# Deeper prefetch of the layer-1 weight chunks at start-up, with extra staging rooms in the replicated-embedding buffer

A Trainium2 kernel in raw Bass, reviewed for correctness before it was run.

## The reference

~~~python
import numpy as np
import jax
import jax.numpy as jnp
def _softmax(x, axis=-1):
    return jax.nn.softmax(x, axis=axis)
def _gelu(x):
    return jax.nn.gelu(x, approximate=True)
def _silu(x):
    return jax.nn.silu(x)
def _sigmoid(x):
    return jax.nn.sigmoid(x)
def _layernorm(x, axis=-1, eps=1e-05):
    m = jnp.mean(x, axis=axis, keepdims=True)
    v = jnp.var(x, axis=axis, keepdims=True)
    return (x - m) / jnp.sqrt(v + eps)
def _scatter_add(tgt, idx, src, axis=0):
    return tgt.at[idx].add(src)
def _segment_sum(src, seg, n):
    return jax.ops.segment_sum(src, seg, n)
kernel_name = 'mk_dlrm_tower_d1_rec_r8_1a0ced'
def setup_inputs(seed: int=0):
    np.random.seed(seed)
    _w = jnp.asarray
    def _rec_inputs():
        import jax
        import jax.numpy as jnp
        _tk = jax.random.key(seed)
        dense_ctx = jax.random.normal(jax.random.fold_in(_tk, 190), (512, 16), jnp.float32)
        ids = jnp.stack([jax.random.randint(jax.random.fold_in(_tk, 200 + f), (512,), 0, v, jnp.int32) for f, v in enumerate([125000, 1250, 12500, 1000, 1250, 1000, 1000, 1000, 1250, 125000, 1250, 1250, 1000, 1250, 125000, 12500, 125000, 125000, 1250, 1000, 1250, 12500, 12500, 12500, 1250, 1250, 1000, 12500, 1000, 1250, 125000, 125000, 1250, 1000, 1250, 1250, 1250, 1000, 1250, 1250])], axis=1)
        tbl_0 = 0.05 * jax.random.normal(jax.random.fold_in(_tk, 500 + 0), (125000, 32), jnp.float32)
        tbl_1 = 0.05 * jax.random.normal(jax.random.fold_in(_tk, 500 + 1), (1250, 32), jnp.float32)
        tbl_2 = 0.05 * jax.random.normal(jax.random.fold_in(_tk, 500 + 2), (12500, 32), jnp.float32)
        tbl_3 = 0.05 * jax.random.normal(jax.random.fold_in(_tk, 500 + 3), (1000, 32), jnp.float32)
        tbl_4 = 0.05 * jax.random.normal(jax.random.fold_in(_tk, 500 + 4), (1250, 32), jnp.float32)
        tbl_5 = 0.05 * jax.random.normal(jax.random.fold_in(_tk, 500 + 5), (1000, 32), jnp.float32)
        tbl_6 = 0.05 * jax.random.normal(jax.random.fold_in(_tk, 500 + 6), (1000, 32), jnp.float32)
        tbl_7 = 0.05 * jax.random.normal(jax.random.fold_in(_tk, 500 + 7), (1000, 32), jnp.float32)
        tbl_8 = 0.05 * jax.random.normal(jax.random.fold_in(_tk, 500 + 8), (1250, 32), jnp.float32)
        tbl_9 = 0.05 * jax.random.normal(jax.random.fold_in(_tk, 500 + 9), (125000, 32), jnp.float32)
        tbl_10 = 0.05 * jax.random.normal(jax.random.fold_in(_tk, 500 + 10), (1250, 32), jnp.float32)
        tbl_11 = 0.05 * jax.random.normal(jax.random.fold_in(_tk, 500 + 11), (1250, 32), jnp.float32)
        tbl_12 = 0.05 * jax.random.normal(jax.random.fold_in(_tk, 500 + 12), (1000, 32), jnp.float32)
        tbl_13 = 0.05 * jax.random.normal(jax.random.fold_in(_tk, 500 + 13), (1250, 32), jnp.float32)
        tbl_14 = 0.05 * jax.random.normal(jax.random.fold_in(_tk, 500 + 14), (125000, 32), jnp.float32)
        tbl_15 = 0.05 * jax.random.normal(jax.random.fold_in(_tk, 500 + 15), (12500, 32), jnp.float32)
        tbl_16 = 0.05 * jax.random.normal(jax.random.fold_in(_tk, 500 + 16), (125000, 32), jnp.float32)
        tbl_17 = 0.05 * jax.random.normal(jax.random.fold_in(_tk, 500 + 17), (125000, 32), jnp.float32)
        tbl_18 = 0.05 * jax.random.normal(jax.random.fold_in(_tk, 500 + 18), (1250, 32), jnp.float32)
        tbl_19 = 0.05 * jax.random.normal(jax.random.fold_in(_tk, 500 + 19), (1000, 32), jnp.float32)
        tbl_20 = 0.05 * jax.random.normal(jax.random.fold_in(_tk, 500 + 20), (1250, 32), jnp.float32)
        tbl_21 = 0.05 * jax.random.normal(jax.random.fold_in(_tk, 500 + 21), (12500, 32), jnp.float32)
        tbl_22 = 0.05 * jax.random.normal(jax.random.fold_in(_tk, 500 + 22), (12500, 32), jnp.float32)
        tbl_23 = 0.05 * jax.random.normal(jax.random.fold_in(_tk, 500 + 23), (12500, 32), jnp.float32)
        tbl_24 = 0.05 * jax.random.normal(jax.random.fold_in(_tk, 500 + 24), (1250, 32), jnp.float32)
        tbl_25 = 0.05 * jax.random.normal(jax.random.fold_in(_tk, 500 + 25), (1250, 32), jnp.float32)
        tbl_26 = 0.05 * jax.random.normal(jax.random.fold_in(_tk, 500 + 26), (1000, 32), jnp.float32)
        tbl_27 = 0.05 * jax.random.normal(jax.random.fold_in(_tk, 500 + 27), (12500, 32), jnp.float32)
        tbl_28 = 0.05 * jax.random.normal(jax.random.fold_in(_tk, 500 + 28), (1000, 32), jnp.float32)
        tbl_29 = 0.05 * jax.random.normal(jax.random.fold_in(_tk, 500 + 29), (1250, 32), jnp.float32)
        tbl_30 = 0.05 * jax.random.normal(jax.random.fold_in(_tk, 500 + 30), (125000, 32), jnp.float32)
        tbl_31 = 0.05 * jax.random.normal(jax.random.fold_in(_tk, 500 + 31), (125000, 32), jnp.float32)
        tbl_32 = 0.05 * jax.random.normal(jax.random.fold_in(_tk, 500 + 32), (1250, 32), jnp.float32)
        tbl_33 = 0.05 * jax.random.normal(jax.random.fold_in(_tk, 500 + 33), (1000, 32), jnp.float32)
        tbl_34 = 0.05 * jax.random.normal(jax.random.fold_in(_tk, 500 + 34), (1250, 32), jnp.float32)
        tbl_35 = 0.05 * jax.random.normal(jax.random.fold_in(_tk, 500 + 35), (1250, 32), jnp.float32)
        tbl_36 = 0.05 * jax.random.normal(jax.random.fold_in(_tk, 500 + 36), (1250, 32), jnp.float32)
        tbl_37 = 0.05 * jax.random.normal(jax.random.fold_in(_tk, 500 + 37), (1000, 32), jnp.float32)
        tbl_38 = 0.05 * jax.random.normal(jax.random.fold_in(_tk, 500 + 38), (1250, 32), jnp.float32)
        tbl_39 = 0.05 * jax.random.normal(jax.random.fold_in(_tk, 500 + 39), (1250, 32), jnp.float32)
        _rk = jax.random.fold_in(_tk, 7)
        W_top1 = 0.049029 * jax.random.normal(jax.random.fold_in(_tk, 801), (416, 512), jnp.float32)
        W_top2 = 0.0441942 * jax.random.normal(jax.random.fold_in(_tk, 802), (512, 256), jnp.float32)
        W_top3 = 0.0625 * jax.random.normal(jax.random.fold_in(_tk, 803), (256, 1), jnp.float32)
        b_top1 = jnp.zeros((512,), jnp.float32)
        b_top2 = jnp.zeros((256,), jnp.float32)
        return (dense_ctx, ids, tbl_0, tbl_1, tbl_2, tbl_3, tbl_4, tbl_5, tbl_6, tbl_7, tbl_8, tbl_9, tbl_10, tbl_11, tbl_12, tbl_13, tbl_14, tbl_15, tbl_16, tbl_17, tbl_18, tbl_19, tbl_20, tbl_21, tbl_22, tbl_23, tbl_24, tbl_25, tbl_26, tbl_27, tbl_28, tbl_29, tbl_30, tbl_31, tbl_32, tbl_33, tbl_34, tbl_35, tbl_36, tbl_37, tbl_38, tbl_39, W_top1, b_top1, W_top2, b_top2, W_top3)
    dense_ctx, ids, tbl_0, tbl_1, tbl_2, tbl_3, tbl_4, tbl_5, tbl_6, tbl_7, tbl_8, tbl_9, tbl_10, tbl_11, tbl_12, tbl_13, tbl_14, tbl_15, tbl_16, tbl_17, tbl_18, tbl_19, tbl_20, tbl_21, tbl_22, tbl_23, tbl_24, tbl_25, tbl_26, tbl_27, tbl_28, tbl_29, tbl_30, tbl_31, tbl_32, tbl_33, tbl_34, tbl_35, tbl_36, tbl_37, tbl_38, tbl_39, W_top1, b_top1, W_top2, b_top2, W_top3 = _rec_inputs()
    def _L0_rec_setup():
        import jax, jax.numpy as jnp
        import numpy as np
        LAYER_SIZES = [200, 200, 200]
        key = jax.random.key(seed)
        ks = jax.random.split(key, 7)
        B, F, D = (256, 40, 32)
        field_nums = [F, 100, 100]
        inp = {'inputs': jax.random.normal(ks[0], (B, F, D), dtype=jnp.float32)}
        for i, size in enumerate(LAYER_SIZES):
            fan_in = field_nums[i] * F
            inp[f'W{i}'] = jax.random.normal(ks[1 + 2 * i], (size, fan_in), dtype=jnp.float32) * (1.0 / np.sqrt(fan_in))
            inp[f'b{i}'] = jnp.zeros((size,), dtype=jnp.float32)
        return inp
    _L0_rec_all = _L0_rec_setup()
    _L0_rec_in = {k: v for k, v in _L0_rec_all.items() if k in ('W0', 'b0', 'W1', 'b1', 'W2', 'b2')}
    del _L0_rec_all
    return {'dense_ctx': dense_ctx, 'ids': ids, 'tbl_0': tbl_0, 'tbl_1': tbl_1, 'tbl_2': tbl_2, 'tbl_3': tbl_3, 'tbl_4': tbl_4, 'tbl_5': tbl_5, 'tbl_6': tbl_6, 'tbl_7': tbl_7, 'tbl_8': tbl_8, 'tbl_9': tbl_9, 'tbl_10': tbl_10, 'tbl_11': tbl_11, 'tbl_12': tbl_12, 'tbl_13': tbl_13, 'tbl_14': tbl_14, 'tbl_15': tbl_15, 'tbl_16': tbl_16, 'tbl_17': tbl_17, 'tbl_18': tbl_18, 'tbl_19': tbl_19, 'tbl_20': tbl_20, 'tbl_21': tbl_21, 'tbl_22': tbl_22, 'tbl_23': tbl_23, 'tbl_24': tbl_24, 'tbl_25': tbl_25, 'tbl_26': tbl_26, 'tbl_27': tbl_27, 'tbl_28': tbl_28, 'tbl_29': tbl_29, 'tbl_30': tbl_30, 'tbl_31': tbl_31, 'tbl_32': tbl_32, 'tbl_33': tbl_33, 'tbl_34': tbl_34, 'tbl_35': tbl_35, 'tbl_36': tbl_36, 'tbl_37': tbl_37, 'tbl_38': tbl_38, 'tbl_39': tbl_39, 'W_top1': W_top1, 'b_top1': b_top1, 'W_top2': W_top2, 'b_top2': b_top2, 'W_top3': W_top3, 'L0_rec_W0': _L0_rec_in['W0'], 'L0_rec_b0': _L0_rec_in['b0'], 'L0_rec_W1': _L0_rec_in['W1'], 'L0_rec_b1': _L0_rec_in['b1'], 'L0_rec_W2': _L0_rec_in['W2'], 'L0_rec_b2': _L0_rec_in['b2']}
def reference(dense_ctx, ids, tbl_0, tbl_1, tbl_2, tbl_3, tbl_4, tbl_5, tbl_6, tbl_7, tbl_8, tbl_9, tbl_10, tbl_11, tbl_12, tbl_13, tbl_14, tbl_15, tbl_16, tbl_17, tbl_18, tbl_19, tbl_20, tbl_21, tbl_22, tbl_23, tbl_24, tbl_25, tbl_26, tbl_27, tbl_28, tbl_29, tbl_30, tbl_31, tbl_32, tbl_33, tbl_34, tbl_35, tbl_36, tbl_37, tbl_38, tbl_39, W_top1, b_top1, W_top2, b_top2, W_top3, L0_rec_W0, L0_rec_b0, L0_rec_W1, L0_rec_b1, L0_rec_W2, L0_rec_b2):
    import jax
    import jax.numpy as jnp
    def _L0_rec_ref(inputs, W0, b0, W1, b1, W2, b2):
        import jax, jax.numpy as jnp
        import numpy as np
        LAYER_SIZES = [200, 200, 200]
        params = [(W0, b0), (W1, b1), (W2, b2)]
        B, F, D = inputs.shape
        h = inputs
        outs = []
        n_layers = len(params)
        for i, (W, bias) in enumerate(params):
            x = jnp.einsum('bhd,bmd->bhmd', h, inputs).reshape(B, -1, D)
            y = jax.nn.relu(jnp.einsum('oi,bid->bod', W, x) + bias[None, :, None])
            if i != n_layers - 1:
                h, direct = jnp.split(y, 2, axis=1)
            else:
                direct = y
            outs.append(direct)
        result = jnp.concatenate(outs, axis=1)
        return result.sum(-1)
    e = jnp.stack([tbl_0[ids[:, 0]], tbl_1[ids[:, 1]], tbl_2[ids[:, 2]], tbl_3[ids[:, 3]], tbl_4[ids[:, 4]], tbl_5[ids[:, 5]], tbl_6[ids[:, 6]], tbl_7[ids[:, 7]], tbl_8[ids[:, 8]], tbl_9[ids[:, 9]], tbl_10[ids[:, 10]], tbl_11[ids[:, 11]], tbl_12[ids[:, 12]], tbl_13[ids[:, 13]], tbl_14[ids[:, 14]], tbl_15[ids[:, 15]], tbl_16[ids[:, 16]], tbl_17[ids[:, 17]], tbl_18[ids[:, 18]], tbl_19[ids[:, 19]], tbl_20[ids[:, 20]], tbl_21[ids[:, 21]], tbl_22[ids[:, 22]], tbl_23[ids[:, 23]], tbl_24[ids[:, 24]], tbl_25[ids[:, 25]], tbl_26[ids[:, 26]], tbl_27[ids[:, 27]], tbl_28[ids[:, 28]], tbl_29[ids[:, 29]], tbl_30[ids[:, 30]], tbl_31[ids[:, 31]], tbl_32[ids[:, 32]], tbl_33[ids[:, 33]], tbl_34[ids[:, 34]], tbl_35[ids[:, 35]], tbl_36[ids[:, 36]], tbl_37[ids[:, 37]], tbl_38[ids[:, 38]], tbl_39[ids[:, 39]]], axis=1)
    z = _L0_rec_ref(e, L0_rec_W0, L0_rec_b0, L0_rec_W1, L0_rec_b1, L0_rec_W2, L0_rec_b2)
    z = z.reshape(z.shape[0], -1)
    h = jnp.concatenate([z, dense_ctx], axis=1)
    h = jnp.maximum(h @ W_top1 + b_top1, 0.0)
    h = jnp.maximum(h @ W_top2 + b_top2, 0.0)
    y = h @ W_top3
    return y
_drawn_inputs = setup_inputs
def setup_inputs(seed=0):
    import zlib
    import numpy as np
    out = dict(_drawn_inputs(seed))
    spreads = {'b_top1': (0.0, 2.0),
     'b_top2': (0.0, 2.0),
     'L0_rec_b0': (0.0, 0.279),
     'L0_rec_b1': (0.0, 0.589),
     'L0_rec_b2': (0.0, 0.8)}
    factors = {'tbl_0': 8.0,
     'tbl_1': 8.0,
     'tbl_2': 8.0,
     'tbl_3': 8.0,
     'tbl_4': 8.0,
     'tbl_5': 8.0,
     'tbl_6': 8.0,
     'tbl_7': 8.0,
     'tbl_8': 8.0,
     'tbl_9': 8.0,
     'tbl_10': 8.0,
     'tbl_11': 8.0,
     'tbl_12': 8.0,
     'tbl_13': 8.0,
     'tbl_14': 8.0,
     'tbl_15': 8.0,
     'tbl_16': 8.0,
     'tbl_17': 8.0,
     'tbl_18': 8.0,
     'tbl_19': 8.0,
     'tbl_20': 8.0,
     'tbl_21': 8.0,
     'tbl_22': 8.0,
     'tbl_23': 8.0,
     'tbl_24': 8.0,
     'tbl_25': 8.0,
     'tbl_26': 8.0,
     'tbl_27': 8.0,
     'tbl_28': 8.0,
     'tbl_29': 8.0,
     'tbl_30': 8.0,
     'tbl_31': 8.0,
     'tbl_32': 8.0,
     'tbl_33': 8.0,
     'tbl_34': 8.0,
     'tbl_35': 8.0,
     'tbl_36': 8.0,
     'tbl_37': 8.0,
     'tbl_38': 8.0,
     'tbl_39': 8.0,
     'L0_rec_W0': 8.0,
     'L0_rec_W1': 8.0,
     'L0_rec_W2': 6.429,
     'dense_ctx': 8.0}
    for name, (base, spread) in spreads.items():
        noise = np.random.default_rng([zlib.crc32(name.encode()), seed]).standard_normal(out[name].shape)
        drawn = base * np.exp(spread * noise) if base else spread * noise
        out[name] = jnp.asarray(drawn.astype(out[name].dtype))
    for name, factor in factors.items():
        out[name] = (out[name] * factor).astype(out[name].dtype)
    return out
~~~

## The kernel before

This version passed the check below.

~~~python
from contextlib import ExitStack
import numpy as np
import concourse.bass as bass
from concourse import mybir
F32 = mybir.dt.float32
F32R = mybir.dt.float32r
I32 = mybir.dt.int32
ALU = mybir.AluOpType
ACT = mybir.ActivationFunctionType
P = 128
BATCH, FIELDS, DIM, DENSE = 512, 40, 32, 16
BLOCK_B = 16
COLS = BLOCK_B * DIM
BLOCKS = BATCH // BLOCK_B
HALF = 100
MAPS = 2 * HALF
DIST = 3
K0 = DIST * FIELDS
TILES0 = 7
K0_LAST = 2 * FIELDS + FIELDS // 2
PAIRS0 = (TILES0 + 1) // 2
WRAP = FIELDS // 2
ROWS_E = FIELDS + WRAP
GH, GM = 25, 5
K1 = GH * GM
HG, MG = HALF // GH, FIELDS // GM
SPREAD = [(0, 16), (16, GH - 16)]
TILES1 = HG * MG
PAIRS1 = TILES1 // 2
MP = MG // 2
PAIRS = PAIRS0 + 2 * PAIRS1
LEAD = PAIRS0 + PAIRS1
XBUF = 3
SBUFS = 3
assert PAIRS % XBUF == 0 and PAIRS % SBUFS == 0
GF = P // BLOCK_B
GATHERS = FIELDS // GF
WRITES = GATHERS + (WRAP + GF - 1) // GF
CHUNK = 4
CHUNKS = TILES1 // CHUNK
AHEAD = 3
PREP = [(1, _c) for _c in range(AHEAD)]
for _k in range(CHUNKS):
    PREP.append((2, _k))
    if _k + AHEAD < CHUNKS:
        PREP.append((1, _k + AHEAD))
STAGED = 3
ZC = 4
ZROWS = HALF + DENSE // ZC
EARLY = BATCH - BLOCK_B
H1T, H2T = 4, 2
TOP_LOADS = 6
def g1_bank(m):
    return (6, 7, 0, 1)[m]
def g2_bank(m):
    return (6, 7)[m]
OUT_BANK = 0
def build_tower(nc, ids, base, table, w0a, w0b, w1, w2, bias, wt1, bt1, wt2, bt2, wt3, dense, out, scratch):
    with ExitStack() as ctx:
        def sb(name, shape, dt=F32):
            return ctx.enter_context(nc.sbuf_tensor(name, shape, dt))
        def sem(name):
            return ctx.enter_context(nc.semaphore(name))
        wh = [sb("wh0", [P, TILES0, MAPS], F32R), sb("wh1", [P, TILES1, MAPS], F32R), sb("wh2", [P, TILES1, MAPS], F32R)]
        wl = [sb("wl0", [P, TILES0, MAPS], F32R), sb("wl1", [P, TILES1, MAPS], F32R), sb("wl2", [P, TILES1, MAPS], F32R)]
        x = sb("x", [P, XBUF, 2, COLS])
        xh = sb("xh", [P, SBUFS, 2, COLS], F32R)
        xl = sb("xl", [P, SBUFS, 2, COLS], F32R)
        e_rep = sb("e_rep", [P, MG, COLS])
        e_near = sb("e_near", [P, 1, COLS])
        e_far = sb("e_far", [P, TILES0, COLS])
        h_rep = [sb("h_rep1", [P, HG, COLS]), sb("h_rep2", [P, HG, COLS])]
        h = sb("h", [P, COLS])
        z = sb("z", [P, 4, BATCH])
        bias_sb = sb("bias_sb", [HALF, 6])
        ids_sb = sb("ids_sb", [P, BLOCKS * GATHERS], I32)
        base_sb = sb("base_sb", [P, GATHERS], I32)
        idx = sb("idx", [P, GATHERS], I32)
        rows = sb("rows", [P, GATHERS, DIM])
        bt1_sb = sb("bt1_sb", [P, H1T])
        bt2_sb = sb("bt2_sb", [P, H2T])
        wt3_sb = sb("wt3_sb", [P, H2T])
        ps = ctx.enter_context(nc.psum_tensor("ps", [P, 8, COLS], F32))
        w0a_st = h_rep[0][:, :, :].rearrange("p a n -> p (a n)")[:, 0:TILES0 * MAPS].rearrange("p (t o) -> p t o", o=MAPS)
        w0b_st = h_rep[1][:, :, :].rearrange("p a n -> p (a n)")[:, 0:TILES0 * MAPS].rearrange("p (t o) -> p t o", o=MAPS)
        w_st = [room.rearrange("p a n -> p (a n)")[:, 0:CHUNK * MAPS].rearrange("p (t o) -> p t o", o=MAPS)
                for room in (h_rep[1][:, 0:2, :], h_rep[1][:, 2:4, :], z[:, 2:4, :])]
        far = e_far[:, :, :].rearrange("p t n -> p (t n)")
        wt1_sb = far[0:ZROWS, 0:2048].rearrange("p (c n) -> p c n", c=ZC)
        wt2_sb = far[:, 2048:3072].rearrange("p (k n) -> p k n", k=H1T)
        g1 = [h_rep[0][:, m, :] for m in range(H1T)]
        g2 = [far[:, 3072:3584], e_near[:, 0, :]]
        y_sb = h[0:1, :]
        ids_loaded = sem("ids_loaded")
        idx_ready = sem("idx_ready")
        gathered = sem("gathered")
        gathered0 = [sem(f"gathered0_{c}") for c in range(GATHERS)]
        scratch_written = sem("scratch_written")
        scratch0_written = sem("scratch0_written")
        w0_loaded = sem("w0_loaded")
        w0_summed = sem("w0_summed")
        w_loaded = [sem(f"w_loaded{b}") for b in range(STAGED)]
        w_high = sem("w_high")
        w_low = sem("w_low")
        w2_low = sem("w2_low")
        bias_loaded = sem("bias_loaded")
        e0_loaded = [sem(f"e0_loaded{q}") for q in range(PAIRS0)]
        e_loaded = [sem(f"e_loaded{p}") for p in range(MP)]
        h_made = [sem("h_made1"), sem("h_made2")]
        h_loaded = [[sem(f"h_loaded{l}_{g}") for g in range(HG)] for l in (1, 2)]
        x_ready = sem("x_ready")
        xh_ready = sem("xh_ready")
        xl_ready = sem("xl_ready")
        x_used = sem("x_used")
        y_read = sem("y_read")
        top_loaded = sem("top_loaded")
        g1_sum = sem("g1_sum")
        g1_ready = sem("g1_ready")
        g2_sum = sem("g2_sum")
        g2_ready = sem("g2_ready")
        out_sum = sem("out_sum")
        y2_last = sem("y2_last")
        z_last = sem("z_last")
        out_ready = sem("out_ready")
        out_written = sem("out_written")
        def stage_tiles(layer, q):
            if layer == 0:
                return 2 * q, min(2, TILES0 - 2 * q), (K0 if 2 * q + 1 < TILES0 else K0_LAST)
            return 2 * q, 2, K1
        block = ctx.enter_context(nc.Block())
        def w_split(layer, c):
            return (w_low, 2 + c) if layer == 1 else (w2_low, 1 + c)
        def write_rows(eng, b, c, f0, top, written):
            n = min(GF, top - f0)
            eng.dma_start(scratch[bass.ds(b * ROWS_E + f0, n), :].rearrange("f (s d) -> (f s) d", d=DIM),
                          rows[0:n * BLOCK_B, c, :]).then_inc(written, 16)
        @block.gpsimd
        def _(pool):
            pool.wait_ge(ids_loaded, 32)
            target = pool.alloc_register("target")
            def gather(b, first=False):
                nc.gpsimd.tensor_tensor(idx[:, :], ids_sb[:, bass.ds(b * GATHERS, GATHERS)], base_sb[:, :],
                                        ALU.add).then_inc(idx_ready, 1)
                pool.reg_mov(target, b + 1)
                pool.wait_ge(ids_loaded, 32)
                pool.wait_ge(idx_ready, target)
                for c in range(GATHERS):
                    landed = gathered0[c] if first else gathered
                    pool.indirect_dma_start(rows[:, c, :], None, table,
                                            bass.IndirectOffsetOnAxis(ap=idx[:, c:c + 1], axis=0)).then_inc(landed, 16)
                if not first:
                    pool.wait_ge(gathered, b * (16 * GATHERS))
                    for c in range(GATHERS):
                        write_rows(pool, b, c, GF * c, FIELDS, scratch_written)
                        if GF * c < WRAP:
                            write_rows(pool, b, c, FIELDS + GF * c, ROWS_E, scratch_written)
                if first:
                    pool.wait_ge(scratch0_written, 16 * WRITES)
                else:
                    pool.wait_ge(scratch_written, b * (16 * WRITES))
            gather(0, first=True)
            gather(1)
            for c in range(CHUNKS):
                n = PREP.index((2, c))
                pool.wait_ge(w_high, n + 2)
                nc.gpsimd.tensor_tensor(wl[2][0:K1, c * CHUNK:(c + 1) * CHUNK, :], w_st[n % STAGED][0:K1],
                                        wh[2][0:K1, c * CHUNK:(c + 1) * CHUNK, :].bitcast(F32),
                                        ALU.subtract).then_inc(w2_low, 1)
            with pool.Fori(2, BLOCKS) as b:
                gather(b)
        @block.sync
        def _(sp):
            target = sp.alloc_register("target")
            def after(signal, count):
                if not isinstance(count, int):
                    sp.reg_mov(target, count)
                    count = target
                sp.wait_ge(bias_loaded, 16)
                sp.wait_ge(signal, count)
            def load_e0(b):
                if isinstance(b, int) and b == 0:
                    sp.wait_ge(scratch0_written, 16 * WRITES)
                else:
                    after(scratch_written, b * (16 * WRITES))
                for kk in range(DIST):
                    sp.dma_start(e_near[kk * FIELDS:(kk + 1) * FIELDS, 0, :],
                                 scratch[bass.ds(b * ROWS_E, FIELDS), :]).then_inc(e0_loaded[0], 16)
                for q in range(PAIRS0):
                    t, tiles, _ = stage_tiles(0, q)
                    for kk in range(DIST):
                        first = scratch[bass.ds(b * ROWS_E + (DIST * t + kk), FIELDS), :]
                        sp.dma_start(e_far[kk * FIELDS:(kk + 1) * FIELDS, t:t + tiles, :],
                                     bass.AP(first.tensor, first.offset, [[COLS, FIELDS], [DIST * COLS, tiles], [1, COLS]]))\
                          .then_inc(e0_loaded[q], 16)
            def load_e(b, p):
                for a in range(2):
                    j = 2 * p + a
                    sp.dma_start(e_rep[0:K1, j, :], scratch[bass.ds(b * ROWS_E + GM * j, GM), :].unsqueeze(0)
                                 .broadcast_to([GH, GM, COLS])).then_inc(e_loaded[p], 16)
            def load_h(layer, count):
                after(h_made[layer - 1], count)
                for g in range(HG):
                    for h0, hn in SPREAD:
                        sp.dma_start(h_rep[layer - 1][GM * h0:GM * (h0 + hn), g, :],
                                     h[GH * g + h0:GH * g + h0 + hn, :].unsqueeze(1)
                                     .broadcast_to([hn, GM, COLS])).then_inc(h_loaded[layer - 1][g], 16)
            sp.dma_start(w0a_st, w0a).then_inc(w0_loaded, 16)
            sp.dma_start(w0b_st, w0b).then_inc(w0_loaded, 16)
            sp.dma_start(bias_sb[:, :], bias).then_inc(bias_loaded, 16)
            for c in range(GATHERS):
                sp.wait_ge(gathered0[c], 16)
                write_rows(sp, 0, c, GF * c, FIELDS, scratch0_written)
            load_e0(0)
            def load_w(n):
                layer, c = PREP[n]
                if n < 2:
                    sp.wait_ge(w0_summed, 1)
                elif n >= STAGED:
                    sp.wait_ge(*w_split(*PREP[n - STAGED]))
                sp.dma_start(w_st[n % STAGED], (w1, w2)[layer - 1][:, c * CHUNK:(c + 1) * CHUNK, :]).then_inc(w_loaded[n % STAGED], 16)
            load_e(0, 0)
            for n in range(STAGED):
                load_w(n)
            load_h(1, 1)
            for n in range(STAGED, len(PREP)):
                if n % 3 == 1 and n // 3 < MP:
                    load_e(0, n // 3)
                load_w(n)
                if n == len(PREP) - 3:
                    sp.wait_ge(x_ready, PAIRS0)
                    load_e0(1)
            sp.wait_ge(*w_split(1, CHUNKS - 1))
            sp.wait_ge(*w_split(2, CHUNKS - 1))
            sp.dma_start(z[HALF:ZROWS, :, :], dense.rearrange("(p c) b -> p c b", c=ZC)).then_inc(top_loaded, 16)
            sp.dma_start(bt1_sb[:, :], bt1).then_inc(top_loaded, 16)
            sp.dma_start(bt2_sb[:, :], bt2).then_inc(top_loaded, 16)
            sp.dma_start(wt3_sb[:, :], wt3).then_inc(top_loaded, 16)
            def turn(i, last):
                at = i * PAIRS + LEAD
                after(x_ready, i * PAIRS + PAIRS0)
                load_h(2, i + 1)
                after(x_ready, at + PAIRS0)
                load_h(1, i + 2)
                if not last:
                    load_e0(i + 2)
                else:
                    sp.dma_start(wt1_sb, wt1).then_inc(top_loaded, 16)
                    sp.dma_start(wt2_sb, wt2.rearrange("(k p) n -> p k n", k=H1T)).then_inc(top_loaded, 16)
                for p in range(MP):
                    after(x_ready, at + (PAIRS0 + HG * (p + 1)))
                    load_e(i + 1, p)
            with sp.Fori(0, BLOCKS - 2) as i:
                turn(i, False)
            turn(BLOCKS - 2, True)
            sp.wait_ge(x_ready, PAIRS * (BLOCKS - 1) + PAIRS0)
            load_h(2, BLOCKS)
            sp.wait_ge(out_ready, 2)
            sp.dma_start(out, y_sb).then_inc(out_written, 16)
            sp.wait_ge(out_written, 16)
        @block.vector
        def _(dve):
            def multiply(layer, q, turn, s, b):
                t, tiles, k = stage_tiles(layer, q)
                n = turn * PAIRS + s
                if not isinstance(n, int) or n >= XBUF:
                    dve.wait_ge(xl_ready, n - (XBUF - 1))
                o = x[0:k, s % XBUF, 0:tiles, :]
                if layer == 0:
                    dve.wait_ge(e0_loaded[q], (b + 1) * (16 * DIST * (2 if q == 0 else 1)))
                    near = e_near[0:k, 0:1, :].broadcast_to([k, tiles, COLS])
                    far_ = e_far[0:k, t:t + tiles, :]
                    nc.vector.tensor_tensor(o, near, far_, ALU.mult).then_inc(x_ready, 1)
                    return
                p, g = q // HG, q % HG
                if p == 0:
                    dve.wait_ge(h_loaded[layer - 1][g], (b + 1) * (16 * len(SPREAD)))
                if g == 0 and layer == 1:
                    dve.wait_ge(e_loaded[p], (b + 1) * (2 * 16))
                nc.vector.tensor_tensor(o, h_rep[layer - 1][0:k, g:g + 1, :].broadcast_to([k, tiles, COLS]),
                                        e_rep[0:k, 2 * p:2 * p + 2, :], ALU.mult).then_inc(x_ready, 1)
            def low_part(layer, q, turn, s):
                t, tiles, k = stage_tiles(layer, q)
                n = turn * PAIRS + s
                dve.wait_ge(xh_ready, n + 1)
                if not isinstance(n, int) or n >= SBUFS:
                    dve.wait_ge(x_used, n - (SBUFS - 1))
                nc.vector.tensor_tensor(xl[0:k, s % SBUFS, 0:tiles, :], x[0:k, s % XBUF, 0:tiles, :],
                                        xh[0:k, s % SBUFS, 0:tiles, :].bitcast(F32), ALU.subtract).then_inc(xl_ready, 1)
            def w_low_part(c):
                if c < 0:
                    src, layer, t, tiles, k = w0a_st, 0, 0, TILES0, K0
                    dve.wait_ge(w_high, 1)
                else:
                    n = PREP.index((1, c))
                    src, layer, t, tiles, k = w_st[n % STAGED], 1, c * CHUNK, CHUNK, K1
                    dve.wait_ge(w_high, n + 2)
                nc.vector.tensor_tensor(wl[layer][0:k, t:t + tiles, :], src[0:k],
                                        wh[layer][0:k, t:t + tiles, :].bitcast(F32), ALU.subtract).then_inc(w_low, 1)
            dve.wait_ge(w0_loaded, 32)
            nc.vector.tensor_tensor(w0a_st[0:K0], w0a_st[0:K0], w0b_st[0:K0], ALU.add).then_inc(w0_summed, 1)
            w_low_part(-1)
            for q in range(PAIRS0):
                multiply(0, q, 0, q, 0)
                if q:
                    low_part(0, q - 1, 0, q - 1)
            low_part(0, PAIRS0 - 1, 0, PAIRS0 - 1)
            for c in range(AHEAD):
                w_low_part(c)
            for q in range(PAIRS1):
                multiply(1, q, 0, PAIRS0 + q, 0)
                if q:
                    low_part(1, q - 1, 0, PAIRS0 + q - 1)
                if q % 2 and q // 2 + AHEAD < CHUNKS:
                    w_low_part(q // 2 + AHEAD)
            ORDER = [(0, q, 1) for q in range(PAIRS0)] + [(2, q, 0) for q in range(PAIRS1)] + [(1, q, 1) for q in range(PAIRS1)]
            with dve.Fori(0, BLOCKS - 1) as i:
                for s, (layer, q, ahead) in enumerate(ORDER):
                    multiply(layer, q, i, LEAD + s, i + ahead)
                    before = ORDER[s - 1]
                    low_part(before[0], before[1], i, LEAD + s - 1)
            low_part(1, PAIRS1 - 1, BLOCKS - 1, LEAD - 1)
            for q in range(PAIRS1):
                multiply(2, q, BLOCKS - 1, LEAD + q, BLOCKS - 1)
                if q:
                    low_part(2, q - 1, BLOCKS - 1, LEAD + q - 1)
            low_part(2, PAIRS1 - 1, BLOCKS - 1, LEAD + PAIRS1 - 1)
            for part in range(2):
                dve.wait_ge(y2_last, part + 1)
                nc.vector.tensor_reduce(z[0:HALF, 2 + part, EARLY:BATCH],
                                        x[0:HALF, part, 0, :].rearrange("p (s d) -> p s d", d=DIM),
                                        mybir.AxisListType.X, ALU.add).then_inc(z_last, 1)
        @block.scalar
        def _(act):
            def high_part(layer, q, turn, s):
                t, tiles, k = stage_tiles(layer, q)
                n = turn * PAIRS + s
                act.wait_ge(x_ready, n + 1)
                if not isinstance(n, int) or n >= SBUFS:
                    act.wait_ge(x_used, n - (SBUFS - 1))
                nc.scalar.activation(xh[0:k, s % SBUFS, 0:tiles, :], x[0:k, s % XBUF, 0:tiles, :],
                                     ACT.Copy).then_inc(xh_ready, 1)
            def w_high_part(n):
                if n == 0:
                    src, layer, t, tiles, k = w0a_st, 0, 0, TILES0, K0
                    act.wait_ge(w0_summed, 1)
                else:
                    layer, c = PREP[n - 1]
                    src, t, tiles, k = w_st[(n - 1) % STAGED], c * CHUNK, CHUNK, K1
                    act.wait_ge(w_loaded[(n - 1) % STAGED], 16 * ((n - 1) // STAGED + 1))
                nc.scalar.activation(wh[layer][0:k, t:t + tiles, :], src[0:k], ACT.Copy).then_inc(w_high, 1)
            def hidden(layer, pairs):
                act.wait_ge(x_used, pairs)
                nc.scalar.activation(h[0:HALF, :], ps[0:HALF, 2 * layer, :], ACT.Relu,
                                     bias=bias_sb[:, 2 * layer:2 * layer + 1]).then_inc(h_made[layer], 1)
            def direct(layer, part, b, s, last=False):
                y = ps[0:HALF, 2 * layer + part, s * DIM:(s + 1) * DIM]
                c = layer if layer < 2 else 2 + part
                ins = nc.scalar.activation(y, y, ACT.Relu, bias=bias_sb[:, 2 * layer + part:2 * layer + part + 1],
                                           accum_out=z[0:HALF, c, bass.ds(b * BLOCK_B + s, 1)])
                if last:
                    ins.then_inc(y_read, 1)
            def directs(layer, parts, b):
                jobs = [(layer, part, b, s) for part in parts for s in range(BLOCK_B)]
                return [(*j, n == len(jobs) - 1) for n, j in enumerate(jobs)]
            act.dma_start(ids_sb[:, :], ids).then_inc(ids_loaded, 16)
            act.dma_start(base_sb[:, :], base).then_inc(ids_loaded, 16)
            w_high_part(0)
            for c in range(GATHERS):
                if GF * c < WRAP:
                    act.wait_ge(gathered0[c], 16)
                    write_rows(act, 0, c, FIELDS + GF * c, ROWS_E, scratch0_written)
            act.wait_ge(bias_loaded, 16)
            for q in range(PAIRS0):
                high_part(0, q, 0, q)
            for n in range(AHEAD):
                w_high_part(n + 1)
            hidden(0, PAIRS0)
            todo = directs(0, [1], 0)
            prepared = AHEAD + 1
            for q in range(PAIRS1):
                high_part(1, q, 0, PAIRS0 + q)
                if q % 2:
                    for _ in range(2):
                        if prepared <= len(PREP):
                            w_high_part(prepared)
                            prepared += 1
                direct(*todo.pop(0))
            def turn(i):
                ORDER = [(0, q) for q in range(PAIRS0)] + [(2, q) for q in range(PAIRS1)] + [(1, q) for q in range(PAIRS1)]
                todo = []
                for s, (layer, q) in enumerate(ORDER):
                    high_part(layer, q, i, LEAD + s)
                    if s == SBUFS - 1:
                        hidden(1, i * PAIRS + LEAD)
                        todo += directs(1, [1], i)
                    elif s == PAIRS0 + HG - 1:
                        hidden(0, i * PAIRS + (LEAD + PAIRS0))
                        todo += directs(0, [1], i + 1)
                    elif s == PAIRS0 + PAIRS1 + SBUFS - 1:
                        act.wait_ge(x_used, i * PAIRS + (LEAD + PAIRS0 + PAIRS1))
                        todo += directs(2, [0, 1], i)
                    else:
                        for _ in range(3):
                            if todo:
                                direct(*todo.pop(0))
                while todo:
                    direct(*todo.pop(0))
            with act.Fori(0, BLOCKS - 1) as i:
                turn(i)
            def hidden_top1(n, lo, hi):
                for m in range(H1T):
                    act.wait_ge(g1_sum, n * H1T + m + 1)
                    nc.scalar.activation(g1[m][:, lo:hi], ps[:, g1_bank(m), lo:hi], ACT.Relu,
                                         bias=bt1_sb[:, m:m + 1]).then_inc(g1_ready, 1)
            def hidden_top2(n, lo, hi):
                for m in range(H2T):
                    act.wait_ge(g2_sum, n * H2T + m + 1)
                    nc.scalar.activation(g2[m][:, lo:hi], ps[:, g2_bank(m), lo:hi], ACT.Relu,
                                         bias=bt2_sb[:, m:m + 1]).then_inc(g2_ready, 1)
            def output(n, lo, hi):
                act.wait_ge(out_sum, n + 1)
                nc.scalar.activation(y_sb[:, lo:hi], ps[0:1, OUT_BANK, lo:hi], ACT.Copy).then_inc(out_ready, 1)
            hidden(1, PAIRS * (BLOCKS - 1) + LEAD)
            hidden_top1(0, 0, EARLY)
            hidden_top2(0, 0, EARLY)
            todo = directs(1, [1], BLOCKS - 1)
            for q in range(PAIRS1):
                high_part(2, q, BLOCKS - 1, LEAD + q)
                if q == HG - 1:
                    output(0, 0, EARLY)
                if q >= HG:
                    for _ in range(2):
                        if todo:
                            direct(*todo.pop(0))
            for part in range(2):
                act.wait_ge(x_used, PAIRS * BLOCKS)
                nc.scalar.activation(x[0:HALF, part, 0, :], ps[0:HALF, 4 + part, :], ACT.Relu,
                                     bias=bias_sb[:, 4 + part:5 + part]).then_inc(y2_last, 1)
            hidden_top1(1, EARLY, BATCH)
            hidden_top2(1, EARLY, BATCH)
            output(1, EARLY, BATCH)
        @block.tensor
        def _(pe):
            def contract(layer, q, turn, at):
                n, s = turn * PAIRS + at, at % SBUFS
                t0, tiles, k_ = stage_tiles(layer, q)
                total = TILES0 if layer == 0 else TILES1
                def mm(half, w, xs, a, start, stop):
                    t = t0 + a
                    return nc.tensor.matmul(ps[0:HALF, 2 * layer + half, :], w[layer][0:k_, t, half * HALF:(half + 1) * HALF],
                                            xs[0:k_, s, a, :], start=start, stop=stop)
                pe.wait_ge(xh_ready, n + 1)
                for a in range(tiles):
                    for half in range(2):
                        mm(half, wh, xh, a, t0 + a == 0, False)
                        mm(half, wl, xh, a, False, False)
                pe.wait_ge(xl_ready, n + 1)
                for a in range(tiles):
                    for half in range(2):
                        last = mm(half, wh, xl, a, False, t0 + a == total - 1)
                last.then_inc(x_used, 1)
            pe.wait_ge(w_low, 1)
            for q in range(PAIRS0):
                contract(0, q, 0, q)
            for q in range(PAIRS1):
                if q % 2 == 0:
                    pe.wait_ge(*w_split(1, q // 2))
                contract(1, q, 0, PAIRS0 + q)
            pe.wait_ge(*w_split(2, CHUNKS - 1))
            with pe.Fori(0, BLOCKS - 1) as i:
                pe.wait_ge(y_read, i * 3 + 1)
                for q in range(PAIRS0):
                    contract(0, q, i, LEAD + q)
                for q in range(PAIRS1):
                    contract(2, q, i, LEAD + PAIRS0 + q)
                pe.wait_ge(y_read, i * 3 + 2)
                for q in range(PAIRS1):
                    contract(1, q, i, LEAD + PAIRS0 + PAIRS1 + q)
            def tower(n, lo, hi):
                for m in range(H1T):
                    for c in range(ZC):
                        last = nc.tensor.matmul(ps[:, g1_bank(m), lo:hi], wt1_sb[:, c, m * P:(m + 1) * P],
                                                z[0:ZROWS, c, lo:hi], start=(c == 0), stop=(c == ZC - 1))
                    last.then_inc(g1_sum, 1)
                for m in range(H2T):
                    for k in range(H1T):
                        if m == 0:
                            pe.wait_ge(g1_ready, n * H1T + k + 1)
                        last = nc.tensor.matmul(ps[:, g2_bank(m), lo:hi], wt2_sb[:, k, m * P:(m + 1) * P],
                                                g1[k][:, lo:hi], start=(k == 0), stop=(k == H1T - 1))
                    last.then_inc(g2_sum, 1)
                for k in range(H2T):
                    pe.wait_ge(g2_ready, n * H2T + k + 1)
                    last = nc.tensor.matmul(ps[0:1, OUT_BANK, lo:hi], wt3_sb[:, k:k + 1], g2[k][:, lo:hi],
                                            start=(k == 0), stop=(k == H2T - 1))
                last.then_inc(out_sum, 1)
            pe.wait_ge(top_loaded, 16 * TOP_LOADS)
            pe.wait_ge(y_read, 3 * (BLOCKS - 1) + 1)
            pe.wait_ge(x_ready, PAIRS * (BLOCKS - 1) + LEAD)
            tower(0, 0, EARLY)
            for q in range(PAIRS1):
                contract(2, q, BLOCKS - 1, LEAD + q)
            pe.wait_ge(z_last, 2)
            pe.wait_ge(y_read, 3 * (BLOCKS - 1) + 2)
            tower(1, EARLY, BATCH)
def kernel(**inputs):
    import concourse.bacc as bacc
    from concourse.bass_utils import run_bass_kernel_spmd
    tables = [np.asarray(inputs[f"tbl_{f}"]) for f in range(FIELDS)]
    starts = np.concatenate([[0], np.cumsum([t.shape[0] for t in tables])[:-1]]).astype(np.int32)
    def lane(a, rows=P):
        return np.concatenate([a, np.zeros((rows - a.shape[0], *a.shape[1:]), a.dtype)]) if a.shape[0] < rows else a
    def cin_weights(w):
        w = np.asarray(w).reshape(MAPS, HG, GH, MP, 2, GM)
        return lane(np.ascontiguousarray(w.transpose(2, 5, 3, 1, 4, 0)).reshape(K1, TILES1, MAPS))
    w0 = np.asarray(inputs["L0_rec_W0"]).reshape(MAPS, FIELDS, FIELDS)
    near = np.zeros((DIST, FIELDS, TILES0, MAPS), w0.dtype)
    far = np.zeros((DIST, FIELDS, TILES0, MAPS), w0.dtype)
    for k in range(FIELDS // 2 + 1):
        for hh in range(FIELDS if k < FIELDS // 2 else FIELDS // 2):
            m = (hh + k) % FIELDS
            near[k % DIST, hh, k // DIST] = w0[:, hh, m]
            if k:
                far[k % DIST, hh, k // DIST] = w0[:, m, hh]
    def cols(v, n):
        return np.ascontiguousarray(np.asarray(v).reshape(n, -1).T)
    arrays = {
        "ids": np.ascontiguousarray(np.asarray(inputs["ids"]).reshape(BLOCKS, BLOCK_B, GATHERS, GF).transpose(3, 1, 0, 2)
                                    .reshape(P, BLOCKS * GATHERS)),
        "base": np.ascontiguousarray(np.repeat(starts.reshape(GATHERS, GF).T, BLOCK_B, axis=0)),
        "table": np.concatenate(tables),
        "w0a": lane(near.reshape(K0, TILES0, MAPS)),
        "w0b": lane(far.reshape(K0, TILES0, MAPS)),
        "w1": cin_weights(inputs["L0_rec_W1"]),
        "w2": cin_weights(inputs["L0_rec_W2"]),
        "bias": np.concatenate([cols(inputs[f"L0_rec_b{n}"], 2) for n in range(3)], axis=1),
        "wt1": np.ascontiguousarray(np.concatenate([
            np.asarray(inputs["W_top1"])[:ZC * HALF].reshape(ZC, HALF, -1).transpose(1, 0, 2),
            np.asarray(inputs["W_top1"])[ZC * HALF:].reshape(DENSE // ZC, ZC, -1)])),
        "bt1": cols(inputs["b_top1"], H1T),
        "wt2": np.asarray(inputs["W_top2"]),
        "bt2": cols(inputs["b_top2"], H2T),
        "wt3": cols(inputs["W_top3"], H2T),
        "dense": np.ascontiguousarray(np.asarray(inputs["dense_ctx"]).T),
    }
    nc = bacc.Bacc("TRN2", target_bir_lowering=False, num_devices=1)
    args = {k: nc.dram_tensor(f"in_{k}", a.shape, mybir.dt.from_np(a.dtype), kind="ExternalInput").ap()
            for k, a in arrays.items()}
    args["out"] = nc.dram_tensor("out_y", (1, BATCH), F32, kind="ExternalOutput").ap()
    args["scratch"] = nc.dram_tensor("scratch_e", (BLOCKS * ROWS_E, COLS), F32, kind="Internal").ap()
    build_tower(nc, **args)
    r = run_bass_kernel_spmd(nc, [{f"in_{k}": a for k, a in arrays.items()}], core_ids=[0])
    return r.results[0]["out_y"].reshape(BATCH, 1)
~~~

## The change

Before the block loop starts, the layer-1 and layer-2 weights are loaded in chunks and split into high and low float32r parts. This version loads six layer-1 chunks at once instead of three, borrowing the parts of `e_rep` that the first block does not need yet as three additional staging rooms. Once the low part of a chunk is taken, its `e_rep` room is given back and the embedding is loaded there. The remaining ten chunks rotate through the original three rooms, so the vector engine does most of the layer-1 splitting before the layer-1 products begin.

~~~diff
--- before.py
+++ after.py
@@ -37,14 +37,10 @@
 GATHERS = FIELDS // GF
 WRITES = GATHERS + (WRAP + GF - 1) // GF
 CHUNK = 4
 CHUNKS = TILES1 // CHUNK
-AHEAD = 3
-PREP = [(1, _c) for _c in range(AHEAD)]
-for _k in range(CHUNKS):
-    PREP.append((2, _k))
-    if _k + AHEAD < CHUNKS:
-        PREP.append((1, _k + AHEAD))
+AHEAD = 6
+PREP = [(1, _c) for _c in range(AHEAD)] + [(2, 0), (2, 1), (1, 6), (2, 2), (2, 3), (1, 7)] + [(2, _c) for _c in range(4, CHUNKS)]
 STAGED = 3
 ZC = 4
 ZROWS = HALF + DENSE // ZC
 EARLY = BATCH - BLOCK_B
@@ -83,9 +79,10 @@
         ps = ctx.enter_context(nc.psum_tensor("ps", [P, 8, COLS], F32))
         w0a_st = h_rep[0][:, :, :].rearrange("p a n -> p (a n)")[:, 0:TILES0 * MAPS].rearrange("p (t o) -> p t o", o=MAPS)
         w0b_st = h_rep[1][:, :, :].rearrange("p a n -> p (a n)")[:, 0:TILES0 * MAPS].rearrange("p (t o) -> p t o", o=MAPS)
         w_st = [room.rearrange("p a n -> p (a n)")[:, 0:CHUNK * MAPS].rearrange("p (t o) -> p t o", o=MAPS)
-                for room in (h_rep[1][:, 0:2, :], h_rep[1][:, 2:4, :], z[:, 2:4, :])]
+                for room in (h_rep[1][:, 0:2, :], h_rep[1][:, 2:4, :], z[:, 2:4, :],
+                             e_rep[:, 2:4, :], e_rep[:, 4:6, :], e_rep[:, 6:8, :])]
         far = e_far[:, :, :].rearrange("p t n -> p (t n)")
         wt1_sb = far[0:ZROWS, 0:2048].rearrange("p (c n) -> p c n", c=ZC)
         wt2_sb = far[:, 2048:3072].rearrange("p (k n) -> p k n", k=H1T)
         g1 = [h_rep[0][:, m, :] for m in range(H1T)]
@@ -98,9 +95,9 @@
         scratch_written = sem("scratch_written")
         scratch0_written = sem("scratch0_written")
         w0_loaded = sem("w0_loaded")
         w0_summed = sem("w0_summed")
-        w_loaded = [sem(f"w_loaded{b}") for b in range(STAGED)]
+        w_loaded = [sem(f"w_loaded{b}") for b in range(AHEAD)]
         w_high = sem("w_high")
         w_low = sem("w_low")
         w2_low = sem("w2_low")
         bias_loaded = sem("bias_loaded")
@@ -127,8 +124,10 @@
             if layer == 0:
                 return 2 * q, min(2, TILES0 - 2 * q), (K0 if 2 * q + 1 < TILES0 else K0_LAST)
             return 2 * q, 2, K1
         block = ctx.enter_context(nc.Block())
+        def w_room(n):
+            return (n, 1) if n < AHEAD else (n % STAGED, n // STAGED)
         def w_split(layer, c):
             return (w_low, 2 + c) if layer == 1 else (w2_low, 1 + c)
         def write_rows(eng, b, c, f0, top, written):
             n = min(GF, top - f0)
@@ -162,9 +161,9 @@
             gather(1)
             for c in range(CHUNKS):
                 n = PREP.index((2, c))
                 pool.wait_ge(w_high, n + 2)
-                nc.gpsimd.tensor_tensor(wl[2][0:K1, c * CHUNK:(c + 1) * CHUNK, :], w_st[n % STAGED][0:K1],
+                nc.gpsimd.tensor_tensor(wl[2][0:K1, c * CHUNK:(c + 1) * CHUNK, :], w_st[w_room(n)[0]][0:K1],
                                         wh[2][0:K1, c * CHUNK:(c + 1) * CHUNK, :].bitcast(F32),
                                         ALU.subtract).then_inc(w2_low, 1)
             with pool.Fori(2, BLOCKS) as b:
                 gather(b)
@@ -214,18 +213,20 @@
             def load_w(n):
                 layer, c = PREP[n]
                 if n < 2:
                     sp.wait_ge(w0_summed, 1)
-                elif n >= STAGED:
-                    sp.wait_ge(*w_split(*PREP[n - STAGED]))
-                sp.dma_start(w_st[n % STAGED], (w1, w2)[layer - 1][:, c * CHUNK:(c + 1) * CHUNK, :]).then_inc(w_loaded[n % STAGED], 16)
+                elif n >= AHEAD:
+                    before = n - AHEAD if n < AHEAD + STAGED else n - STAGED
+                    sp.wait_ge(*w_split(*PREP[before]))
+                sp.dma_start(w_st[w_room(n)[0]], (w1, w2)[layer - 1][:, c * CHUNK:(c + 1) * CHUNK, :]).then_inc(w_loaded[w_room(n)[0]], 16)
             load_e(0, 0)
-            for n in range(STAGED):
+            for n in range(AHEAD):
                 load_w(n)
             load_h(1, 1)
-            for n in range(STAGED, len(PREP)):
-                if n % 3 == 1 and n // 3 < MP:
-                    load_e(0, n // 3)
+            for p in range(1, MP):
+                sp.wait_ge(*w_split(1, AHEAD - MP + p))
+                load_e(0, p)
+            for n in range(AHEAD, len(PREP)):
                 load_w(n)
                 if n == len(PREP) - 3:
                     sp.wait_ge(x_ready, PAIRS0)
                     load_e0(1)
@@ -291,9 +292,9 @@
                     src, layer, t, tiles, k = w0a_st, 0, 0, TILES0, K0
                     dve.wait_ge(w_high, 1)
                 else:
                     n = PREP.index((1, c))
-                    src, layer, t, tiles, k = w_st[n % STAGED], 1, c * CHUNK, CHUNK, K1
+                    src, layer, t, tiles, k = w_st[w_room(n)[0]], 1, c * CHUNK, CHUNK, K1
                     dve.wait_ge(w_high, n + 2)
                 nc.vector.tensor_tensor(wl[layer][0:k, t:t + tiles, :], src[0:k],
                                         wh[layer][0:k, t:t + tiles, :].bitcast(F32), ALU.subtract).then_inc(w_low, 1)
             dve.wait_ge(w0_loaded, 32)
@@ -309,10 +310,10 @@
             for q in range(PAIRS1):
                 multiply(1, q, 0, PAIRS0 + q, 0)
                 if q:
                     low_part(1, q - 1, 0, PAIRS0 + q - 1)
-                if q % 2 and q // 2 + AHEAD < CHUNKS:
-                    w_low_part(q // 2 + AHEAD)
+                if q in (7, 9):
+                    w_low_part(AHEAD + (q - 7) // 2)
             ORDER = [(0, q, 1) for q in range(PAIRS0)] + [(2, q, 0) for q in range(PAIRS1)] + [(1, q, 1) for q in range(PAIRS1)]
             with dve.Fori(0, BLOCKS - 1) as i:
                 for s, (layer, q, ahead) in enumerate(ORDER):
                     multiply(layer, q, i, LEAD + s, i + ahead)
@@ -344,10 +345,10 @@
                     src, layer, t, tiles, k = w0a_st, 0, 0, TILES0, K0
                     act.wait_ge(w0_summed, 1)
                 else:
                     layer, c = PREP[n - 1]
-                    src, t, tiles, k = w_st[(n - 1) % STAGED], c * CHUNK, CHUNK, K1
-                    act.wait_ge(w_loaded[(n - 1) % STAGED], 16 * ((n - 1) // STAGED + 1))
+                    src, t, tiles, k = w_st[w_room(n - 1)[0]], c * CHUNK, CHUNK, K1
+                    act.wait_ge(w_loaded[w_room(n - 1)[0]], 16 * w_room(n - 1)[1])
                 nc.scalar.activation(wh[layer][0:k, t:t + tiles, :], src[0:k], ACT.Copy).then_inc(w_high, 1)
             def hidden(layer, pairs):
                 act.wait_ge(x_used, pairs)
                 nc.scalar.activation(h[0:HALF, :], ps[0:HALF, 2 * layer, :], ACT.Relu,
@@ -378,13 +379,11 @@
             todo = directs(0, [1], 0)
             prepared = AHEAD + 1
             for q in range(PAIRS1):
                 high_part(1, q, 0, PAIRS0 + q)
-                if q % 2:
-                    for _ in range(2):
-                        if prepared <= len(PREP):
-                            w_high_part(prepared)
-                            prepared += 1
+                if q and prepared <= len(PREP):
+                    w_high_part(prepared)
+                    prepared += 1
                 direct(*todo.pop(0))
             def turn(i):
                 ORDER = [(0, q) for q in range(PAIRS0)] + [(2, q) for q in range(PAIRS1)] + [(1, q) for q in range(PAIRS1)]
                 todo = []
~~~

## The check

The check is the build for the chip, then a run in the instruction-level simulator with its race detector on. The run must end, and the outputs must be finite and agree with the reference within bounds. The ways it can end:

A. it passes
B. a data race: two accesses to the same memory (SBUF, PSUM or DRAM) that nothing orders, a PSUM bank conflict among them
C. a semaphore race: a wait that different increments can meet, or an increment or clear that is not ordered with a wait and can change what the wait sees
D. deadlock or hang: instructions wait on each other for ever, whether the build finds the cycle, the simulator stops, or the run times out
E. NaN or inf turns up in an output or on the way
F. wrong values: finite, but they differ from the reference by more than the check allows
G. a read of memory that was never written or still holds another tile's data, or an access out of bounds
H. the build refuses the kernel: no space, an operand or instruction that the hardware rules do not allow, or a check of the builder such as low-precision accumulation
I. the chip stops the program with an error

## The review, before the run

The change touches only start-up: chunk order, staging rooms, and the points where ACT, DVE, Pool and SP meet.

**PREP.** n=0..5 are (1,0)..(1,5). n=6..15 are (2,0),(2,1),(1,6),(2,2),(2,3),(1,7),(2,4)..(2,7). All 16 chunks appear once, and each layer is in ascending order, so `w_split` counts (`2 + c` on `w_low`, `1 + c` on `w2_low`) still hold.

**Room counts.** `w_room` gives room 0 to n=0,6,9,12,15 with counts 1..5, room 1 to n=1,7,10,13 and room 2 to n=2,8,11,14 with counts 1..4. Rooms 3..5 are used once. `n // STAGED` matches because n=6 yields 2. All four users of `w_st` go through `w_room`.

**Room reuse.**
- n=6,7,8 wait for `w_low` 2,3,4, which release chunks 0,1,2.
- n=9 waits for `w2_low` 1, n=10 for `w2_low` 2, and n=11 for `w_low` 8.
- n=12 and n=13 wait for `w2_low` 3 and 4, n=14 for `w_low` 9, and n=15 for `w2_low` 5.
- Each is the previous tenant of the same room. The low part itself waited `w_high >= n + 2`, so ACT's read is covered too.

**The e_rep rooms (least trust).** Rooms 3,4,5 are `e_rep[:, 2:4]`, `[:, 4:6]` and `[:, 6:8]`. `load_e(0, 0)` writes only planes 0:2.
- For p=1,2,3, `sp.wait_ge(*w_split(1, AHEAD - MP + p))` waits for chunk 3,4,5, or `w_low` 5,6,7. Those chunks lie in planes 2p:2p+2.
- The chain is load, `w_loaded`, ACT, `w_high`, DVE, `w_low`, SP, so both the write and the reads of the weights precede the embedding DMA.
- DVE reads the new data only after `e_loaded[p]` reaches 32.

**Deadlock before layer 1.** SP issues loads 0..5 before `load_h(1, 1)`. ACT runs the six `w_high_part` calls for these chunks before `hidden`. DVE runs the six `w_low_part` calls for these chunks before its first layer-1 multiply. None of these needs anything later on SP.

**Deadlock inside layer 1.** ACT prepares n=q+5 at q=1..10. Two places are tight.
- At q=6 ACT waits for load 11, which needs `w_low` 8. DVE supplies it at q=7 after `multiply(1,7)`, which needs `xl_ready` 9, and `low_part(1,6)`, which needs `xh_ready` 11. ACT has already done `high_part(1,6)`. The low part needs `w_high` 10, reached at ACT q=3.
- At q=9 ACT waits for load 14, which needs `w_low` 9. DVE supplies it after `low_part(1,8)`, which needs `xh_ready` 13 from ACT q=8, with `w_high` 13 reached at q=6.
- Loads 9,10,12,13,15 need Pool chunks whose `w_high` thresholds (8,9,11,12,14) are met at ACT q=1,2,4,5,7, each earlier than the ACT step that waits.
- PE has chunks 0..5 early. It needs `w_low` 8 at q=12 and 9 at q=14, and DVE gives those at q=7 and q=9. `x_used` therefore keeps moving.

**Other aliases.** Rooms 0 and 1 overlap `w0b_st`; loads 0 and 1 wait for `w0_summed`. Before the dense rows of `z` and the first `load_h(2, …)`, SP waits for `w_low` 9 and `w2_low` 8. The first layer-2 `direct` write to `z[:, 2:4]` comes after PE waits for `w2_low` 8.

**Block 1 embeddings.** `load_e0(1)` still follows `x_ready >= 4` and Pool's completed scratch writes.

**Sizes and numerics.** 800 of 1024 columns are used per room. Three semaphores are added, leaving the total near 55; the Trainium skill's overview gives 256. PSUM banks, matmul order and arithmetic are unchanged.

Chances: A 93%, B 2%, C 1%, D 2%, E 0.3%, F 0.7%, G 0.5%, H 0.4%, I 0.1%.

Forecast: A

## The result

The version passed the check.

## Which parts matter

Each of these was run through the same check:

- the change without its part at lines 87 to 102 (from `for room in (h_rep[1][:, 0:2, :], h_rep[1][:, 2:4, :], z[:, 2:4, :])]`) of the kernel before: was refused by the build ("IndexError: list index out of range /   line 549, in kernel: build_tower(nc, **args) /   line 169, in build_tower: @block.sync")
- the change without its part at lines 218 to 227 (from `elif n >= STAGED:`) of the kernel before: deadlocked ("DeadlockException: Deadlock detected! / simulate(): machine quiescent with 55 timeline(s) still parked — deadlock: /   core 0 I-103: parked on SemWait { wait: SyncWait { sync_type: semaphore, id: 118, ant_name: Some("w_high"), wait_mode: sem_ge_imm, wait_value: Some(8), wait_reg: None }, receive_overhead_ns: 35 }")
- the change without its part at lines 348 to 386 (from `src, t, tiles, k = w_st[(n - 1) % STAGED], c * CHUNK, CHUNK, K1`) of the kernel before: deadlocked ("DeadlockException: Deadlock detected! / simulate(): machine quiescent with 55 timeline(s) still parked — deadlock: /   core 0 I-103: parked on SemWait { wait: SyncWait { sync_type: semaphore, id: 118, ant_name: Some("w_high"), wait_mode: sem_ge_imm, wait_value: Some(8), wait_reg: None }, receive_overhead_ns: 35 }")

## Why

The staging rooms must agree in four places: the buffer list, the loads on SP, the readers on ACT, DVE and Pool, and the semaphores. `w_room(n)` is the shared map. It sends n=0..5 to rooms 0..5 and later n to `n % STAGED` with count `n // STAGED`. Room 0 gets n=0,6,9,12,15 and counts 1..5.

**Runs with a part left out.** All three concern this agreement.
- With the old three-entry lists, the build stopped with "IndexError: list index out of range" in `@block.sync`. SP is the first traced user of rooms 3..5, because Pool's chunks all have n of 6 or more.
- With SP's old loading code, only `w_loaded[0]` to `w_loaded[2]` are ever incremented. ACT's `w_high_part(4)` waits on `w_loaded[3]`, which has no incrementer.
- With ACT's old code, `w_high_part(4)` waits for `w_loaded[0]` to reach 32. On ACT that wait stands before `hidden(0, PAIRS0)`. On SP, `load_h(1, 1)` stands before the load of n=6, which gives the second 16. So ACT waits for SP's later load, and SP waits for ACT's later `h_made`.

In both deadlocks `w_high` stops at 4. The line shown, a wait for `w_high` 8, fits only Pool's chunk (2,0), with n=6. It is a downstream victim.

**Return of the e_rep rooms.** Before `load_e(0, p)`, SP runs `sp.wait_ge(*w_split(1, AHEAD - MP + p))`. For p=1,2,3 this is `w_low` 5,6,7, the low parts of chunks 3,4,5, which lie in planes 2p and 2p+1. Each low part first waited for ACT's read through `w_high`. Without these waits the embedding DMA could overwrite weights being read (not run).

**Reuse of rooms 0..2.** The line `before = n - AHEAD if n < AHEAD + STAGED else n - STAGED` names the previous tenant: n=6,7,8 wait for n=0,1,2, and n=9 waits for n=6. With `n - STAGED` throughout, n=6 would wait for the tenant of room 3. That wait asks for a higher count than needed but is safe, since `w_low` rises in chunk order, and SP has by then already waited for `w_low` 7 before `load_e(0, 3)` (not run).

**Place of the two late DVE splits.** `if q in (7, 9):` has limits on both sides.
- Chunk 6 needs `w_high` 10, which ACT gives at q=3 after `high_part(1, 3)`. On DVE the split must therefore stand after `multiply(1, 3)`.
- ACT stops at q=6 for load 11, which needs `w_low` 8, the split of chunk 6. At DVE's q=7 the step before the split is `low_part(1, 6)`, which needs `xh_ready` 11. ACT has already given that.
- At q=8, `low_part(1, 7)` would need `xh_ready` 12. ACT's `high_part(1, 7)` stands behind the stopped wait, so q=8 would deadlock (not run). With the split at the end of a step, as here, q=7 is the last step that works for chunk 6.
- For chunk 7 the same count makes q=10 the last step that works (not run). ACT's wait at its own q=9 stands after `high_part(1, 9)`.

**What the runs do not settle.** The new `PREP` order, the DVE positions and the DVE and Pool room indices were not left out separately. Pool's new index gives the same rooms as `n % STAGED` for its chunks. The ACT part holds both the room indices and the new preparation rhythm, so that run does not separate them. No run shows whether start-up became faster.

## On a chip

The pass gives no time on a chip, so it leaves open whether the deeper prefetch shortens start-up. The Trainium skill's SBUF page says that a Vector instruction with two SBUF inputs contends with a GpSimd instruction that reads SBUF, and here DVE's products and splits can overlap Pool's splits. For the accuracy of the float32r split on a chip, nothing is shown.

## The review in hindsight

The forecast of A was right. Two steps decided it.

The first was placing the six early loads against the other engines: "SP issues loads 0..5 before `load_h(1, 1)`" and "None of these needs anything later on SP". The run with ACT's old code breaks exactly this property, since ACT then needs the load of n=6, which stands after `load_h(1, 1)`.

The second was following ACT's stop at q=6 to DVE's q=7 with real counts, `xl_ready` 9, `xh_ready` 11 and `w_high` 10. That closed the likeliest cycle. The review called the place tight and could have measured the margin: one pair later there would be a cycle.

The room counts, the previous tenants and the `w_low` thresholds 5,6,7 for the `e_rep` planes all agree with the code.

## What to carry to other kernels

When staging slots are added or renumbered, check that the loader, every reader, the buffer list and the per-slot semaphores use the same map. Here the old loader or the old ACT reader alone left a wait that could not be met. For each wait in an in-order engine, find whether the instruction that satisfies it stands behind something the waiter must do first. The wait named in a deadlock message may be a victim further down the chain, so follow the waits back to an increment that has no source or to a cycle of waits.
